# A change to a kernel

A Trainium2 kernel in raw Bass. Each change is traced through the code before it is run; then its result is given, and at the end why.

## The inputs

From the reference program:

~~~python
kernel_name = 'mk_adaln_d1_jaxref_r8_2e1a45'
~~~

The reference program's inputs, by name, type and shape:

~~~text
L0_attn_hidden_states: float32 [1, 1024, 512]
L0_attn_w_qkv: float32 [512, 6144]
L0_attn_w_o: float32 [4096, 512]
L0_ffn_gate_qweight: int32 [64, 1376]
L0_ffn_gate_scales: float16 [4, 1376]
L0_ffn_gate_zeros: int32 [4, 172]
L0_ffn_up_qweight: int32 [64, 1376]
L0_ffn_up_scales: float16 [4, 1376]
L0_ffn_up_zeros: int32 [4, 172]
L0_ffn_down_qweight: int32 [172, 512]
L0_ffn_down_scales: float16 [11, 512]
L0_ffn_down_zeros: int32 [11, 64]
L0_c: float32 [1, 512]
L0_wmod: float32 [512, 3072]
~~~

## The kernel

This version passes the check below. Parts that the changes do not touch are left out, as marked.

~~~python
import numpy as np
import concourse.bass as bass
from concourse import mybir
F32 = mybir.dt.float32
F32R = mybir.dt.float32r
F16 = mybir.dt.float16
I32 = mybir.dt.int32
ALU = mybir.AluOpType
ACT = mybir.ActivationFunctionType
P = 128
S = 1024
H = 512
NH, NKV, D = 32, 8, 128
G = NH // NKV
NT = S // P
KT = H // P
HALF = 512
INTER = 1376
PACK = 8
NC_FULL, C_LAST = INTER // P, INTER % P
NCH = NC_FULL + 1
ROWS = P // PACK
MASKED = 1.0e30
EPS = 1e-5
PAIRS = NKV // 2
# ... lines 26 to 48 stand in the diff
for _u, (_k, _hd, _g) in enumerate(USES):
# ... lines 50 to 56 stand in the diff
def block_index(hd, i, s):
# ... lines 58 to 64 stand in the diff
def slots(i):
    return range(i + 1 + LAG)
def uses_of(unit):
    return sorted({f[2] for f in FILL.get(unit, [])}) if unit else []
def next_unit(hd, i):
# ... lines 70 to 78 stand in the diff
        size = int(np.prod(shape[1:])) * mybir.dt.size(dtype)
        where = at[0] if offset is None else offset
        if offset is None:
            at[0] += (size + 31) // 32 * 32
        return nc.alloc_sbuf_tensor_at(name, shape, dtype, offset=where)
# ... lines 84 to 87 left out
    mod_cols = place("mod_cols", [P, 4, KT], F32)
    stats = place("stats", [P, NT, 6], F32)
    moments = place("moments", [P, NT, 2], F32)
    std = place("std", [P, NT], F32)
    rstd = place("rstd", [P, NT], F32)
    eps_col = place("eps_col", [P, 1], F32)
    silu_c = place("silu_c", [P, KT], F32)
# ... lines 95 to 101 left out
    probs = place("probs", [P, 2, G, S], F32)
# ... lines 103 to 114 left out
    sdist = place("sdist", [P, S], F32)
# ... lines 116 to 121 left out
    inv = place("inv", [P, 2, G], F32)
# ... lines 123 to 129 stand in the diff
    silu_b = place("silu_b", [P, KT, P], F32)
    g_tmp = place("g_tmp", [P, 2, H], F32)
    at[0] = base
    wmod2 = place("wmod2", [P, 3, KT, H], F32, base)
    silu_b2 = place("silu_b2", [P, KT, P], F32, base + 3 * KT * H * 4)
    t_hi = place("t_hi", [P, NCH, S], F32R)
# ... lines 136 to 142 stand in the diff
    at[0] = ring_at
# ... lines 144 to 148 left out
    wf = place("wf", [P, 2, KT * P], F32)
# ... lines 150 to 152 left out
    o16 = place("o16", [P, 2, H], F16)
# ... lines 154 to 160 stand in the diff
    zd = place("zd", [P, 2, H // PACK], I32)
    d_hi = place("d_hi", [P, 2, H], F32R)
# ... lines 163 to 173 stand in the diff
    waits_passed = sem("waits_passed")
    x_in_sem = [sem(f"x_loaded{t}") for t in range(NT)]
    c_loaded = sem("c_loaded")
    consts_loaded = sem("consts_loaded")
    mod_loaded = [sem(f"mod_loaded{m}") for m in range(6)]
    silu_step = sem("silu_step")
    silu_exp = sem("silu_exp")
    silu_ready = sem("silu_ready")
    mod_done = sem("mod_done")
    cols_ready = sem("cols_ready")
    gate_a_ready = sem("gate_a_ready")
    gate_row = sem("gate_row")
    gate_step = sem("gate_step")
    stat_step = sem("stat_step")
    var_ready = sem("var_ready")
    std_ready = sem("std_ready")
    xn_ready = sem("xn_ready")
    xn_moved = sem("xn_moved")
    ln_f_done = sem("ln_f_done")
    h_hi_done = sem("h_hi_done")
    h_lo_dve = sem("h_lo_dve")
    h_lo_pool = sem("h_lo_pool")
    w_loaded = [sem(f"w_loaded{i}") for i in range(RING)]
    w_hi_done = sem("w_hi_done")
    w_ready = sem("w_ready")
# ... lines 199 to 205 left out
    proj_split = sem("proj_split")
    s_done = sem("s_done")
    s_biased = sem("s_biased")
# ... lines 209 to 214 left out
    pt_split = sem("pt_split")
    pv_done = sem("pv_done")
    o_hi_done = sem("o_hi_done")
    o_split = sem("o_split")
    y_done = sem("y_done")
    x_added = sem("x_added")
    shifts_loaded = sem("shifts_loaded")
    gu_loaded = [sem(f"gu_loaded{i}") for i in range(2)]
    dq_step = sem("dq_step")
    wf_ready = sem("wf_ready")
    wf_hi = sem("wf_hi")
    wf_split = sem("wf_split")
# ... lines 227 to 230 left out
    act_ready = sem("act_ready")
    act_hi = sem("act_hi")
    act_split = sem("act_split")
    d_loaded = [sem(f"d_loaded{i}") for i in range(2)]
    d_used = sem("d_used")
    y2_done = sem("y2_done")
# ... lines 237 to 243 stand in the diff
    def use_columns(u, it):
        kind, hd, g = USES[u]
        if kind == "q":
# ... lines 247 to 253 stand in the diff
        @block.sync
        def _(sp):
# ... lines 256 to 314 left out
            for c in range(NCH):
                if c >= 2:
                    sp.wait_ge(wf_ready, 4 + 2 * NCH + (c - 1))
# ... lines 318 to 336 stand in the diff
                    pool.tensor_tensor(wo_raw[:, g, :], wo_raw[:, g, :], gate_a[:, :], ALU.mult
# ... lines 338 to 363 left out
                for hd in range(2):
                    for i in range(NT):
                        nxt = next_unit(hd, i)
                        if nxt:
                            for g in range(G):
                                normalise(*nxt, g)
                            for u in uses_of(next_unit(*nxt)):
# ... lines 371 to 377 stand in the diff
                                   wf[:, m, 0:KT * width].rearrange("p (k n) -> p k n", k=KT),
                                   r32(gu_hi[:, par, m, :, 0:width]), ALU.subtract).then_inc(wf_split, 1)
            def lo_activation(n, c, half, width):
                pool.wait_ge(act_hi, n + 1)
# ... lines 382 to 418 stand in the diff
                    nc.scalar.activation(ln_f[:, k % LNF, :], ps[:, LN_BANK(half, f), :], ACT.Identity,
                                         scale=mod_cols[:, scale_col, f:f + 1],
                                         bias=mod_cols[:, bias_col, f:f + 1]).then_inc(ln_f_done, 1)
            layer_norm(0, 0, 1, ln_f)
            with act.Fori(0, PAIRS) as it:
# ... lines 424 to 430 stand in the diff
                                                   scale=consts[:, 0, hd, n:n + 1])
                    elif kind == "k":
# ... lines 433 to 437 left out
                def exponential(hd, i, g):
                    n = (hd * NT + i) * G + g
                    act.wait_ge(shift_ready, it * (UNITS * G) + (n + 1))
                    rows = probs[:, i % 2, g, 0:(i + 1) * P]
                    nc.scalar.activation(rows, rows, ACT.Exp, scale=consts[:, 2, hd, g:g + 1],
# ... lines 443 to 452 stand in the diff
                        waiting = []
                        for s in slots(i):
                            if s <= i:
                                b = block_index(hd, i, s)
                                act.wait_ge(t_done, it * BLOCKS + (b + 2))
                                act.wait_ge(pv_done, it * BLOCKS + (b + 1))
                                nc.scalar.activation(pt_hi[:, b % PT, :], ps[:, T_BANK + b % 2, :], ACT.Copy
# ... lines 460 to 471 stand in the diff
                            act.wait_ge(y_done, it * UNITS + hd * NT + 1)
# ... lines 473 to 476 left out
                        n = hd * NT + i
# ... lines 478 to 484 stand in the diff
                    act.wait_ge(up_done, n // 2 * 2 - 2)
                nc.scalar.activation(gu_hi[:, par, m, :, 0:width],
                                     wf[:, m, 0:KT * width].rearrange("p (k n) -> p k n", k=KT), ACT.Copy
                                     ).then_inc(wf_hi, 1)
            def ffn_chunk(c, par, width, following):
                for half in range(2):
                    n = c * 2 + half
                    act.wait_ge(gate_done, n + 1)
                    if n >= 1:
                        act.wait_ge(silu_done, n)
                    nc.scalar.activation(sig[0:width, :], ps[0:width, 2 * (n % 4), :], ACT.Sigmoid
                                         ).then_inc(sig_done, 1)
# ... lines 497 to 516 stand in the diff
                    act.wait_ge(fin_step, t - 1)
                nc.scalar.activation(o16[:, t % 2, :], ps[:, t, :], ACT.Copy).then_inc(o16_done, 1)
        @block.vector
        def _(dve):
# ... lines 521 to 535 left out
            dve.tensor_copy(silu_b[:, :, :], silu_c[:, :].unsqueeze(2).to_broadcast([P, KT, P])
# ... lines 537 to 548 stand in the diff
                dve.wait_ge(gate_step, count + 1)
                dve.tensor_scalar(size, size, 0.25, None, ALU.max).then_inc(gate_step, 1)
                dve.tensor_scalar(value, value, 0.0, 2.0, ALU.is_ge, ALU.mult).then_inc(gate_step, 1)
                dve.wait_ge(gate_step, count + 3)
                dve.scalar_tensor_tensor(out=gate, in0=value, scalar=-1.0, in1=size, op0=ALU.add,
# ... lines 554 to 562 stand in the diff
                for f in range(KT):
# ... lines 564 to 583 stand in the diff
            dve.wait_ge(gate_step, 2)
            dve.sem_inc(cols_ready, 1)
# ... lines 586 to 595 left out
            with dve.Fori(0, PAIRS) as it:
# ... lines 597 to 603 stand in the diff
                                                       scalar=consts[:, 0, hd, n:n + 1],
                                                       in1=r32(q_hi[:, n, tok]), op0=ALU.mult, op1=ALU.subtract)
                    elif kind == "k":
                        ins = dve.tensor_tensor(k_lo[:, tok], bank, r32(k_hi[:, tok]), ALU.subtract)
                    else:
                        ins = dve.tensor_tensor(v_lo[:, :, n, :],
                                                bank[:, 0:2 * D].rearrange("p (a d) -> p a d", a=2),
                                                r32(v_hi[:, :, n, :]), ALU.subtract)
                    ins.then_inc(proj_split, 1)
                def bias_and_minimum(hd, i, g, blocks_before):
                    n = (hd * NT + i) * G + g
# ... lines 615 to 626 stand in the diff
                                      consts[:, 1, hd, g:g + 1], ALU.mult).then_inc(shift_ready, 1)
                def invert(hd, i, g):
                    dve.wait_ge(exp_done, it * (UNITS * G) + ((hd * NT + i) * G + g + 1))
                    dve.reciprocal(inv[:, i % 2, g:g + 1], rowsum[:, i % 2, g:g + 1]).then_inc(inv_ready, 1)
                def add_product(n):
# ... lines 632 to 635 left out
                    dve.wait_ge(y_done, it * UNITS + (n + 2))
                    dve.tensor_tensor(x[:, i, :], ps[:, M_BANK, :], x[:, i, :], ALU.add).then_inc(x_added, 1)
# ... lines 638 to 649 stand in the diff
                        waiting, exps = [], []
                        for s in slots(i):
                            if s <= i:
                                b = block_index(hd, i, s)
# ... lines 654 to 662 stand in the diff
                                    bias_and_minimum(*nxt, g, block_index(hd, i, 0))
# ... lines 664 to 669 stand in the diff
                                add_product(NT - 1)
                        for g in waiting:
# ... lines 672 to 679 left out
                        dve.wait_ge(o_hi_done, it * UNITS + (n + 1))
# ... lines 681 to 704 stand in the diff
                n_dq[0] += 1
                dve.wait_ge(loaded, count)
# ... lines 707 to 725 left out
                dve.scalar_tensor_tensor(out=w[0:rows, 0:size].rearrange("p (k n) -> p k n", k=groups),
# ... lines 727 to 739 stand in the diff
                    dve.wait_ge(sig_done, n + 1)
                    if n >= 1:
                        dve.wait_ge(act_ready, n)
                    dve.tensor_tensor(act1[0:width, :], ps[0:width, 2 * (n % 4), :], sig[0:width, :], ALU.mult
                                      ).then_inc(silu_done, 1)
                    dve.wait_ge(silu_done, n + 1)
                    dve.wait_ge(up_done, n + 1)
                    if n >= 2:
# ... lines 748 to 776 stand in the diff
            pe.sem_inc(t_done, 1)
            pe.sem_inc(pv_done, PT)
            pe.sem_inc(y_done, 1)
            def products(out_ap, terms, done=None):
                for n, (l_hi, l_lo, r_hi, r_lo) in enumerate(terms):
                    pe.matmul(out_ap, l_hi, r_hi, start=(n == 0), stop=False)
                    pe.matmul(out_ap, l_hi, r_lo, start=False, stop=False)
                    ins = pe.matmul(out_ap, l_lo, r_hi, start=False, stop=(n == len(terms) - 1))
                return ins
# ... lines 786 to 799 left out
            def transpose_rows(n, half, xn):
                for t in range(half * 4, half * 4 + 4):
# ... lines 802 to 808 stand in the diff
                for k in (half * KT + KT - 2, half * KT + KT - 1):
                    pe.wait_ge(*h_lo_done(n, k))
# ... lines 811 to 814 left out
            pe.wait_ge(cols_ready, 1)
# ... lines 816 to 834 stand in the diff
# ... lines 835 to 843 left out
                    ins.then_inc(proj_done, 1)
                def score(hd, i, g):
# ... lines 846 to 864 stand in the diff
                        ins = pe.transpose(ps[:, T_BANK + b % 2, g * P:(g + 1) * P],
# ... lines 866 to 879 left out
                def output_product(n, groups_before):
                    pe.wait_ge(o_split, it * UNITS + (n + 2))
                    pe.wait_ge(wo_ready, it * (2 * G) + ((n // NT + 1) * G + 1))
                    pe.wait_ge(x_added, it * UNITS + (n + 1))
                    pe.wait_ge(proj_split, it * NG + (groups_before + 1))
# ... lines 885 to 897 stand in the diff
                        nxt = next_unit(hd, i)
# ... lines 899 to 913 stand in the diff
# ... lines 914 to 920 left out
            pe.wait_ge(cols_ready, 2)
            pe.wait_ge(gate_row, 2)
# ... lines 923 to 929 stand in the diff
                    if c == 0:
                        wait_h(1, half)
# ... lines 932 to 955 stand in the diff
# ... lines 956 to 992 left out
~~~

## The check

Each version is built for the chip and then run in the instruction-level simulator with its race detector on. The run must end, and the outputs must be finite and agree with the reference within bounds. A version can fail by a data race, a semaphore race, a deadlock, NaN or inf, wrong values, a read of memory that it has not written, or a refusal by the build. The simulator fills memory that was never written with NaN and refuses most reads of bytes that still belong to an earlier tile.

## Change 1, to the kernel above

~~~diff
--- before.py
+++ after.py
@@ -26,23 +26,32 @@
 UNITS = 2 * NT
 BLOCKS = NT * (NT + 1)
 A, B = 0, 1
-USES = ([("k", A, 0), ("v", A, 0), ("v", B, 0)] + [("q", A, g) for g in range(G)]
+GATE_BANK = 3
+T_BANK, O_BANK, M_BANK = 4, 6, 7
+USES = ([("k", A, 0)] + [("q", A, g) for g in range(G)] + [("v", A, 0), ("v", B, 0)]
         + [("q", A, g) for g in range(G)] + [("q", B, g) for g in range(G)] + [("k", B, 0)]
         + [("q", B, g) for g in range(G)])
 NU = len(USES)
 RING = 4
 LAG = 2
+NORM_PARTS = [[slice(0, 4), slice(4, 8)], [slice(0, 8)]]
+NORM_PARTS_BEFORE = [0, 2]
+FINB = 4
+XNB = 4
 LNF = 4
 PT = 3
 USE_QA1, USE_QB0, USE_KB, USE_QB1 = 7, 11, 15, 16
-HEAD_GROUPS = ([("k", A, 0, h) for h in range(2)] + [("v", A, t, 0) for t in range(NT)]
-               + [("q", A, g, 0) for g in range(G)])
+HEAD_GROUPS = ([("k", A, 0, 0)] + [("q", A, g, 0) for g in range(G - 1)] + [("k", A, 0, 1), ("q", A, G - 1, 0)]
+               + [("v", A, t, 0) for t in range(NT)])
+HEAD_USES = [0, 1, 2, 3, 0, 4] + [5] * NT
+HEAD_BANKS = (4, 5, 6)
+SCORES_AFTER = [6, 7, 9, 10]
 FILL = {}
 for _i in range(G):
     FILL[(A, _i)] = [(0, ("q", A, _i, 1), USE_QA1 + _i)]
     FILL[(A, G + _i)] = [(0, ("q", B, _i, 0), USE_QB0 + _i)]
     FILL[(B, _i)] = [(0, ("q", B, _i, 1), USE_QB1 + _i)]
-FILL[(A, NT - 1)] += [(1, ("k", B, 0, 0), USE_KB), (2, ("k", B, 0, 1), USE_KB)]
+FILL[(A, NT - 1)] += [(2, ("k", B, 0, 0), USE_KB), (4, ("k", B, 0, 1), USE_KB)]
 GROUPS = HEAD_GROUPS + [f[1] for hd in range(2) for i in range(NT) for f in FILL.get((hd, i), [])]
 NG = len(GROUPS)
 LAST_GROUP = []
@@ -50,7 +59,7 @@
     _of = [n for n, (k, hd, m, half) in enumerate(GROUPS)
            if k == _k and (k == "v" or hd == _hd) and (k != "q" or m == _g)]
     if _k == "q":
-        _of = [_of[0 if _u in range(3, USE_QA1) or _u in range(USE_QB0, USE_KB) else 1]]
+        _of = [_of[0 if _u < USE_QA1 or _u in range(USE_QB0, USE_KB) else 1]]
     LAST_GROUP.append(max(_of))
 def group_index(kind, hd, n, half):
     return GROUPS.index((kind, hd, n, half))
@@ -58,7 +67,7 @@
     return hd * (BLOCKS // 2) + i * (i + 1) // 2 + s
 def score_slots(hd, i):
     if hd == A and i == NT - 1:
-        return [3, 4, 5, 6]
+        return [5, 6, 7, 7]
     return {0: [0, 0, 1, 1], 1: [0, 0, 1, 2], 4: [0, 1, 3, 4], 5: [0, 1, 3, 4], 6: [0, 2, 3, 5]}.get(i, [0, 1, 2, 3])
 def wo_slot(hd, i):
     return i + 1
@@ -70,9 +79,10 @@
     if i + 1 < NT:
         return hd, i + 1
     return (B, 0) if hd == A else None
-def score_banks(i):
-    n = (i + 1) * P
-    return [max(256, min(n, 512))] + ([max(256, n - 512)] if n > 512 else [])
+def group_bank(n):
+    return HEAD_BANKS[n % len(HEAD_BANKS)] if n < len(HEAD_GROUPS) else M_BANK
+def score_width(i):
+    return (i + 1) * P if i < 4 else (i + 1) * P // 2
 def build(nc, x_in, w_qkv, w_o, qw, sc, zr, c_in, w_mod, sqrt_dist, head_table, ident_in, shift_in, out):
     at = [((nc.sbuf_base if not callable(nc.sbuf_base) else nc.sbuf_base()) + 63) // 64 * 64]
     def place(name, shape, dtype, offset=None):
@@ -123,7 +133,7 @@
     assert at[0] <= (nc.sbuf_usable_end() if callable(nc.sbuf_usable_end) else nc.sbuf_usable_end), at[0]
     at[0] = base
     wmod = place("wmod", [P, 3, KT, H], F32)
-    xn = place("xn", [P, 2, H], F32)
+    xn = place("xn", [P, XNB, H], F32)
     ln_f = place("ln_f", [P, LNF, HALF], F32)
     c_col = place("c_col", [P, KT], F32)
     c_tmp = place("c_tmp", [P, 3, KT], F32)
@@ -136,7 +146,8 @@
     t_lo = place("t_lo", [P, NCH, S], F32R)
     ln_f2_at = at[0] - LNF * HALF * 4
     ln_f2 = place("ln_f2", [P, LNF, HALF], F32, ln_f2_at)
-    xn2 = place("xn2", [P, 2, H], F32, ln_f2_at - 2 * H * 4)
+    xn2 = place("xn2", [P, XNB, H], F32, ln_f2_at - XNB * H * 4)
+    gu_at = at[0]
     gu_hi = place("gu_hi", [P, 2, 2, KT, P], F32R)
     gu_lo = place("gu_lo", [P, 2, 2, KT, P], F32R)
     assert at[0] <= ring_at
@@ -154,7 +165,6 @@
     assert at[0] <= wo_raw_at
     at[0] = wo_raw_at
     q4 = place("q4", [P, 2, 2, KT, P], I32)
-    act2_at = at[0]
     act2 = place("act2", [P, 2, HALF], F32)
     qd = place("qd", [P, 2, H], I32)
     sd = place("sd", [P, 2, H], F16)
@@ -163,11 +173,9 @@
     d_lo = place("d_lo", [P, 2, H], F32R)
     gate_b = place("gate_b", [P, H], F32)
     gate_size = place("gate_size", [P, H], F32)
-    fin = place("fin", [P, 2, H], F32, act2_at)
+    fin = place("fin", [P, FINB, H], F32, gu_at)
     assert at[0] <= (nc.sbuf_usable_end() if callable(nc.sbuf_usable_end) else nc.sbuf_usable_end), at[0]
     ps = nc.alloc_psum_tensor("ps", [P, 8, 512], F32)
-    GATE_BANK = 3
-    T_BANK, O_BANK, M_BANK = 4, 6, 7
     def r32(ap):
         return ap.bitcast(F32)
     sem = lambda name: nc.alloc_semaphore(name)
@@ -237,7 +245,7 @@
     o16_done = sem("o16_done")
     fin_step = sem("fin_step")
     fin_ready = sem("fin_ready")
-    out_stored = [sem(f"out_stored{i}") for i in range(2)]
+    out_stored = [sem(f"out_stored{i}") for i in range(FINB)]
     def alone(eng):
         eng.sem_inc(waits_passed, 1)
     W3 = w_qkv.rearrange("(k p) n -> p k n", p=P)
@@ -247,7 +255,9 @@
             return it * (2 * G * D) + (hd * G + g) * D
         return it * (2 * D) + (NH * D + (NKV * D if kind == "v" else 0) + hd * D)
     def h_lo_done(n, k):
-        return (h_lo_pool if k % 2 else h_lo_dve), n * KT + k // 2 + 1
+        if n == 0:
+            return h_lo_dve, k + 1
+        return (h_lo_pool, k // 2 + 1) if k % 2 else (h_lo_dve, 2 * KT + k // 2 + 1)
     LN_BANK = lambda half, f: half * KT + f
     block = nc.Block()
     with block:
@@ -318,19 +328,18 @@
                 load_down(c)
             for t in range(NT):
                 sp.wait_ge(fin_ready, t + 1)
-                sp.dma_start(out[t * P:(t + 1) * P, :], fin[:, t % 2, :]).then_inc(out_stored[t % 2], 16)
-            for i in range(2):
-                sp.wait_ge(out_stored[i], 16 * (NT // 2))
+                sp.dma_start(out[t * P:(t + 1) * P, :], fin[:, t % FINB, :]).then_inc(out_stored[t % FINB], 16)
+            for i in range(FINB):
+                sp.wait_ge(out_stored[i], 16 * (NT // FINB))
         @block.gpsimd
         def _(pool):
             pool.sem_inc(w_ready, RING)
-            def layer_norm(n, ln_f):
-                for k in range(1, 2 * KT, 2):
+            def layer_norm(n, ln_f, half):
+                for k in range(half * KT + 1, (half + 1) * KT, 2):
                     tok, f = slice(k // KT * HALF, (k // KT + 1) * HALF), k % KT
                     pool.wait_ge(h_hi_done, n * 2 * KT + k + 1)
                     pool.tensor_tensor(h_lo[:, f, tok], ln_f[:, k % LNF, :], r32(h_hi[:, f, tok]),
                                        ALU.subtract).then_inc(h_lo_pool, 1)
-            layer_norm(0, ln_f)
             with pool.Fori(0, PAIRS) as it:
                 def scale_wo(hd, g):
                     pool.wait_ge(wo_loaded, it * 32 + (hd + 1) * 16)
@@ -371,7 +380,6 @@
                                 split_use(u)
                         if hd == A and i >= G:
                             scale_wo(B, i - G)
-            layer_norm(1, ln_f2)
             def lo_weights(n, m, par, width):
                 pool.wait_ge(wf_hi, n + 1)
                 pool.tensor_tensor(gu_lo[:, par, m, :, 0:width],
@@ -382,37 +390,48 @@
                 tok = slice(half * HALF, (half + 1) * HALF)
                 pool.tensor_tensor(t_lo[0:width, c, tok], act2[0:width, half, :], r32(t_hi[0:width, c, tok]),
                                    ALU.subtract).then_inc(act_split, 1)
+            for half in range(2):
+                lo_weights(half, half, 0, P)
+                layer_norm(1, ln_f2, half)
             def ffn_chunk(c, par, width, following):
                 if following:
                     for m in range(2):
                         lo_weights((c + 1) * 2 + m, m, 1 - par, following)
+                else:
+                    lo_down(0)
                 for half in range(2):
                     lo_activation(c * 2 + half, c, half, width)
-            for m in range(2):
-                lo_weights(m, m, 0, P)
-            for c in range(NC_FULL):
-                ffn_chunk(c, c % 2, P, P if c + 1 < NC_FULL else C_LAST)
-            ffn_chunk(NC_FULL, 0, C_LAST, 0)
-            for c in range(NCH):
+            def lo_down(c):
                 n = P if c < NC_FULL else C_LAST
                 pool.wait_ge(wf_hi, 2 * NCH + c + 1)
                 pool.tensor_tensor(d_lo[0:n, c % 2, :], wf[0:n, c % 2, :], r32(d_hi[0:n, c % 2, :]),
                                    ALU.subtract).then_inc(wf_split, 1)
+            for c in range(NC_FULL):
+                ffn_chunk(c, c % 2, P, P if c + 1 < NC_FULL else C_LAST)
+            ffn_chunk(NC_FULL, 0, C_LAST, 0)
+            for c in range(1, NCH):
+                lo_down(c)
         @block.scalar
         def _(act):
             act.dma_start(c_col[:, :], c_in).then_inc(c_loaded, 16)
             wm = w_mod.rearrange("(k p) (m n) -> p m k n", p=P, m=6)
-            for j, m in enumerate((1, 0, 2)):
+            for j, m in enumerate((1, 0)):
                 act.dma_start(wmod[:, j, :, :], wm[:, m, :, :]).then_inc(mod_loaded[m], 16)
             act.wait_ge(c_loaded, 16)
             nc.scalar.activation(c_tmp[:, 0, :], c_col[:, :], ACT.Exp, scale=-1.0).then_inc(silu_exp, 1)
-            def layer_norm(n, scale_col, bias_col, ln_f):
-                act.wait_ge(var_ready, n + 1)
-                nc.scalar.activation(std[:, :], moments[:, :, 1], ACT.Sqrt, bias=eps_col[:, 0:1]
-                                     ).then_inc(std_ready, 1)
-                act.wait_ge(cols_ready, n + 1)
+            act.wait_ge(x_in_sem[NT - 1], 16)
+            act.dma_start(wmod[:, 2, :, :], wm[:, 2, :, :]).then_inc(mod_loaded[2], 16)
+            def layer_norm(n, scale_col, bias_col, ln_f, between=(None, None)):
+                for tiles in NORM_PARTS[n]:
+                    act.wait_ge(var_ready, NORM_PARTS_BEFORE[n] + NORM_PARTS[n].index(tiles) + 1)
+                    nc.scalar.activation(std[:, tiles], moments[:, tiles, 1], ACT.Sqrt, bias=eps_col[:, 0:1]
+                                         ).then_inc(std_ready, 1)
                 for k in range(2 * KT):
                     half, f = k // KT, k % KT
+                    if f == 0 and between[half]:
+                        between[half]()
+                    if k == 0:
+                        act.wait_ge(cols_ready, n + 1)
                     act.wait_ge(xn_moved, n * NT + (half + 1) * (NT // 2))
                     if k >= LNF:
                         act.wait_ge(*h_lo_done(n, k - LNF))
@@ -424,7 +443,7 @@
                 def project_hi(kind, hd, n, half):
                     G_i = group_index(kind, hd, n, half)
                     act.wait_ge(proj_done, it * NG + (G_i + 2))
-                    bank = ps[:, G_i % 4 if G_i < len(HEAD_GROUPS) else M_BANK, :]
+                    bank = ps[:, group_bank(G_i), :]
                     tok = slice(half * HALF, (half + 1) * HALF)
                     if kind == "q":
                         ins = nc.scalar.activation(q_hi[:, n, tok], bank, ACT.Copy,
@@ -443,10 +462,10 @@
                                          bias=shift[:, i % 2, g:g + 1],
                                          accum_out=rowsum[:, i % 2, g:g + 1]).then_inc(exp_done, 1)
                 act.wait_ge(head_consts, it + 1)
-                for grp in HEAD_GROUPS:
+                for j, grp in enumerate(HEAD_GROUPS):
                     project_hi(*grp)
-                for g in range(G):
-                    exponential(A, 0, g)
+                    if j - 1 in SCORES_AFTER:
+                        exponential(A, 0, SCORES_AFTER.index(j - 1))
                 for hd in range(2):
                     for i in range(NT):
                         nxt = next_unit(hd, i)
@@ -460,12 +479,10 @@
                                                      ).then_inc(pt_hi_done, 1)
                             for g in waiting:
                                 exponential(*nxt, g)
-                            waiting = []
+                            waiting = [g for g in range(G) if nxt and score_slots(hd, i)[g] == s]
                             for slot, grp, _u in FILL.get((hd, i), []):
                                 if slot == s:
                                     project_hi(*grp)
-                            if nxt:
-                                waiting = [g for g in range(G) if score_slots(hd, i)[g] == s]
                         for g in waiting:
                             exponential(*nxt, g)
                         if i == 0:
@@ -478,7 +495,6 @@
                         act.wait_ge(pv_done, it * BLOCKS + (block_index(hd, i, i) + 1 + PT))
                         act.wait_ge(y_done, it * UNITS + (n + 1))
                         nc.scalar.activation(o_hi[:, :], ps[:, O_BANK, :], ACT.Copy).then_inc(o_hi_done, 1)
-            layer_norm(1, 2, 3, ln_f2)
             def hi_weights(n, m, par, width):
                 act.wait_ge(wf_ready, n + 5)
                 if n >= 4:
@@ -497,20 +513,23 @@
                     if half == 0 and following:
                         for m in range(2):
                             hi_weights((c + 1) * 2 + m, m, 1 - par, following)
+                    elif half == 0:
+                        hi_down(0)
                     act.wait_ge(act_ready, n + 1)
                     nc.scalar.activation(t_hi[0:width, c, half * HALF:(half + 1) * HALF],
                                          act2[0:width, half, :], ACT.Copy).then_inc(act_hi, 1)
-            for m in range(2):
-                hi_weights(m, m, 0, P)
-            for c in range(NC_FULL):
-                ffn_chunk(c, c % 2, P, P if c + 1 < NC_FULL else C_LAST)
-            ffn_chunk(NC_FULL, 0, C_LAST, 0)
-            for c in range(NCH):
+            def hi_down(c):
                 n = P if c < NC_FULL else C_LAST
                 act.wait_ge(wf_ready, 4 + 2 * NCH + c + 1)
                 if c >= 2:
                     act.wait_ge(d_used, c - 1)
                 nc.scalar.activation(d_hi[0:n, c % 2, :], wf[0:n, c % 2, :], ACT.Copy).then_inc(wf_hi, 1)
+            layer_norm(1, 2, 3, ln_f2, (lambda: hi_weights(0, 0, 0, P), lambda: hi_weights(1, 1, 0, P)))
+            for c in range(NC_FULL):
+                ffn_chunk(c, c % 2, P, P if c + 1 < NC_FULL else C_LAST)
+            ffn_chunk(NC_FULL, 0, C_LAST, 0)
+            for c in range(1, NCH):
+                hi_down(c)
             for t in range(NT):
                 act.wait_ge(y2_done, t + 1)
                 if t >= 2:
@@ -537,12 +556,14 @@
                             ).then_inc(silu_ready, 1)
             def statistics(t):
                 dve.bn_stats(stats[:, t, :], x[:, t, :]).then_inc(stat_step, 1)
-            def aggregate(count):
+            def aggregate(tiles, count):
                 dve.wait_ge(stat_step, count)
-                for t in range(NT):
+                for t in range(tiles.start, tiles.stop):
                     dve.bn_aggr(moments[:, t, :], stats[:, t, :]).then_inc(stat_step, 1)
-                dve.wait_ge(stat_step, count + NT)
+                count += tiles.stop - tiles.start
+                dve.wait_ge(stat_step, count)
                 dve.sem_inc(var_ready, 1)
+                return count
             def clamp(gate, size, value, count):
                 dve.scalar_tensor_tensor(out=size, in0=value, scalar=-1.0, in1=value, op0=ALU.mult, op1=ALU.max
                                          ).then_inc(gate_step, 1)
@@ -554,9 +575,9 @@
                                          op1=ALU.mult).then_inc(gate_step, 1)
             def normalise_rows(n, half, xn):
                 for t in range(half * 4, half * 4 + 4):
-                    if t >= 2:
-                        dve.wait_ge(xn_moved, n * NT + t - 1)
-                    dve.tensor_scalar(xn[:, t % 2, :], x[:, t, :], moments[:, t, 0:1], rstd[:, t:t + 1],
+                    if t >= XNB:
+                        dve.wait_ge(xn_moved, n * NT + t - XNB + 1)
+                    dve.tensor_scalar(xn[:, t % XNB, :], x[:, t, :], moments[:, t, 0:1], rstd[:, t:t + 1],
                                       ALU.subtract, ALU.mult).then_inc(xn_ready, 1)
             def split_rows(n, half, ln_f):
                 tok = slice(half * HALF, (half + 1) * HALF)
@@ -564,20 +585,25 @@
                     k = half * KT + f
                     dve.wait_ge(ln_f_done, n * 2 * KT + k + 1)
                     dve.tensor_copy(h_hi[:, f, tok], ln_f[:, k % LNF, :]).then_inc(h_hi_done, 1)
-                    if k % 2 == 0:
+                    if n == 0 or k % 2 == 0:
                         dve.wait_ge(h_hi_done, n * 2 * KT + k + 1)
                         dve.tensor_tensor(h_lo[:, f, tok], ln_f[:, k % LNF, :], r32(h_hi[:, f, tok]),
                                           ALU.subtract).then_inc(h_lo_dve, 1)
-            def inverse_std(n, count):
-                dve.wait_ge(std_ready, n + 1)
-                dve.reciprocal(rstd[:, :], std[:, :]).then_inc(stat_step, 1)
-                dve.wait_ge(stat_step, count)
-            for t in range(NT):
-                dve.wait_ge(x_in_sem[t], 16)
-                statistics(t)
-            aggregate(NT)
-            inverse_std(0, 2 * NT + 1)
-            normalise_rows(0, 0, xn)
+            def inverse_std(tiles, part, count):
+                dve.wait_ge(std_ready, part + 1)
+                dve.reciprocal(rstd[:, tiles], std[:, tiles]).then_inc(stat_step, 1)
+                dve.wait_ge(stat_step, count + 1)
+                return count + 1
+            count = 0
+            for half in range(2):
+                tiles = NORM_PARTS[0][half]
+                for t in range(tiles.start, tiles.stop):
+                    dve.wait_ge(x_in_sem[t], 16)
+                    statistics(t)
+                count = aggregate(tiles, count + 4)
+                count = inverse_std(tiles, half, count)
+                if half == 0:
+                    normalise_rows(0, 0, xn)
             dve.wait_ge(mod_done, 1)
             dve.tensor_scalar(mod_cols[:, 0, :], ps[:, 4, 0:KT], 1.0, None, ALU.add).then_inc(gate_step, 1)
             dve.tensor_copy(mod_cols[:, 1, :], ps[:, 4, KT:2 * KT]).then_inc(gate_step, 1)
@@ -597,7 +623,7 @@
                 def project_lo(kind, hd, n, half):
                     G_i = group_index(kind, hd, n, half)
                     dve.wait_ge(proj_hi, it * NG + (G_i + 1))
-                    bank = ps[:, G_i % 4 if G_i < len(HEAD_GROUPS) else M_BANK, :]
+                    bank = ps[:, group_bank(G_i), :]
                     tok = slice(half * HALF, (half + 1) * HALF)
                     if kind == "q":
                         ins = dve.scalar_tensor_tensor(out=q_lo[:, n, tok], in0=bank,
@@ -615,12 +641,13 @@
                     dve.wait_ge(s_done, it * (UNITS * G) + (n + 1))
                     dve.wait_ge(t_done, it * BLOCKS + (blocks_before + 1))
                     alone(dve)
-                    w = (i + 1) * P
-                    bank = 2 * (g % 2)
+                    w, wb = (i + 1) * P, score_width(i)
+                    nb, bank = w // wb, 2 * (g % 2)
                     dve.tensor_tensor_reduce(
-                        out=probs[:, i % 2, g, 0:w],
-                        in0=ps[:, bank:bank + 2, :].rearrange("p b n -> p (b n)")[:, 0:w],
-                        in1=sdist[:, S - w:S], scale=1.0, scalar=3.0e38, op0=ALU.add, op1=ALU.min,
+                        out=probs[:, i % 2, g, 0:w].rearrange("p (b n) -> p b n", b=nb),
+                        in0=ps[:, bank:bank + nb, 0:wb],
+                        in1=sdist[:, S - w:S].rearrange("p (b n) -> p b n", b=nb),
+                        scale=1.0, scalar=3.0e38, op0=ALU.add, op1=ALU.min,
                         accum_out=low[:, i % 2, g:g + 1]).then_inc(s_biased, 1)
                     dve.wait_ge(s_biased, it * (UNITS * G) + (n + 3))
                     dve.tensor_tensor(shift[:, i % 2, g:g + 1], low[:, i % 2, g:g + 1],
@@ -638,12 +665,12 @@
                 dve.tensor_copy(consts[:, :, :, :], table[:, bass.ds(it, 1), :, :, :].rearrange(
                     "p a c h g -> p (a c) h g")).then_inc(head_consts, 1)
                 dve.wait_ge(head_consts, it + 1)
-                for grp in HEAD_GROUPS:
+                for j, grp in enumerate(HEAD_GROUPS):
                     project_lo(*grp)
-                for g in range(G):
-                    bias_and_minimum(A, 0, g, 0)
-                for g in range(G):
-                    invert(A, 0, g)
+                    if j in SCORES_AFTER:
+                        bias_and_minimum(A, 0, SCORES_AFTER.index(j), 0)
+                    if j - 2 in SCORES_AFTER:
+                        invert(A, 0, SCORES_AFTER.index(j - 2))
                 for hd in range(2):
                     for i in range(NT):
                         nxt = next_unit(hd, i)
@@ -654,9 +681,6 @@
                                 dve.wait_ge(pt_hi_done, it * BLOCKS + (b + 1))
                                 dve.tensor_tensor(pt_lo[:, b % PT, :], ps[:, T_BANK + b % 2, :],
                                                   r32(pt_hi[:, b % PT, :]), ALU.subtract).then_inc(pt_split, 1)
-                            for slot, grp, _u in FILL.get((hd, i), []):
-                                if slot == s:
-                                    project_lo(*grp)
                             if nxt:
                                 fresh = [g for g in range(G) if score_slots(hd, i)[g] == s]
                                 for g in fresh:
@@ -664,6 +688,9 @@
                                 for g in waiting:
                                     invert(*nxt, g)
                                 waiting = fresh
+                            for slot, grp, _u in FILL.get((hd, i), []):
+                                if slot == s:
+                                    project_lo(*grp)
                             if s == wo_slot(hd, i) and i > 0:
                                 add_product(hd * NT + i - 1)
                             elif s == wo_slot(hd, i) and hd == B:
@@ -681,24 +708,6 @@
                         dve.tensor_tensor(o_lo[:, :], ps[:, O_BANK, :], r32(o_hi[:, :]), ALU.subtract
                                           ).then_inc(o_split, 1)
                 add_product(UNITS - 1)
-            dve.wait_ge(x_added, PAIRS * UNITS + 1)
-            statistics(NT - 1)
-            total = 2 * NT + 1 + PAIRS * (NT - 1) + 1
-            aggregate(total)
-            inverse_std(1, total + NT + 1)
-            dve.tensor_copy(silu_b2[:, :, :], silu_c[:, :].unsqueeze(2).to_broadcast([P, KT, P])
-                            ).then_inc(silu_ready, 1)
-            normalise_rows(1, 0, xn2)
-            dve.wait_ge(mod_done, 3)
-            dve.tensor_scalar(mod_cols[:, 2, :], ps[:, T_BANK, 0:KT], 1.0, None, ALU.add).then_inc(gate_step, 1)
-            dve.tensor_copy(mod_cols[:, 3, :], ps[:, T_BANK, KT:2 * KT]).then_inc(gate_step, 1)
-            dve.wait_ge(gate_step, 8)
-            dve.sem_inc(cols_ready, 1)
-            dve.wait_ge(mod_done, 4)
-            dve.tensor_copy(gate_b[:, :], ps[:, T_BANK + 1, :]).then_inc(gate_row, 1)
-            normalise_rows(1, 1, xn2)
-            split_rows(1, 0, ln_f2)
-            dve.wait_ge(shifts_loaded, 16)
             def dequantise(n, q, z, s, w, groups, rows, loaded, count, buffer_free):
                 width = q.shape[-1]
                 k = n_dq[0]
@@ -727,13 +736,33 @@
                                          in0=dif[0:rows, 0:size].rearrange("p (k n) -> p k n", k=groups),
                                          scalar=-1.0, in1=s, op0=ALU.add, op1=ALU.mult).then_inc(wf_ready, 1)
             n_dq = [0]
-            def dequantise_gu(c, par, width):
-                for m in range(2):
+            def dequantise_gu(c, par, width, which=(0, 1)):
+                for m in which:
                     n = 2 * c + m
                     dequantise(n, q4[:, par, m, :, 0:width], z4[:, par, m, :, 0:width // PACK],
                                s4[:, par, m, :, 0:width], wf[:, m, :], KT, P, gu_loaded[par],
                                (c // 2 + 1) * 16 * 2 * (KT + 2),
                                (lambda: dve.wait_ge(wf_split, n - 1)) if n >= 2 else None)
+            dve.wait_ge(x_added, PAIRS * UNITS + 1)
+            statistics(NT - 1)
+            count = aggregate(slice(0, NT), count + PAIRS * (NT - 1) + 1)
+            inverse_std(slice(0, NT), 2, count)
+            normalise_rows(1, 0, xn2)
+            dve.tensor_copy(silu_b2[:, :, :], silu_c[:, :].unsqueeze(2).to_broadcast([P, KT, P])
+                            ).then_inc(silu_ready, 1)
+            dve.wait_ge(shifts_loaded, 16)
+            dequantise_gu(0, 0, P, (0,))
+            dve.wait_ge(mod_done, 3)
+            dve.tensor_scalar(mod_cols[:, 2, :], ps[:, T_BANK, 0:KT], 1.0, None, ALU.add).then_inc(gate_step, 1)
+            dve.tensor_copy(mod_cols[:, 3, :], ps[:, T_BANK, KT:2 * KT]).then_inc(gate_step, 1)
+            dve.wait_ge(gate_step, 8)
+            dve.sem_inc(cols_ready, 1)
+            dequantise_gu(0, 0, P, (1,))
+            split_rows(1, 0, ln_f2)
+            dve.wait_ge(mod_done, 4)
+            dve.tensor_copy(gate_b[:, :], ps[:, T_BANK + 1, :]).then_inc(gate_row, 1)
+            normalise_rows(1, 1, xn2)
+            split_rows(1, 1, ln_f2)
             def ffn_chunk(c, par, width, following):
                 for half in range(2):
                     n = c * 2 + half
@@ -748,29 +777,28 @@
                         dve.wait_ge(act_split, n - 1)
                     dve.tensor_tensor(act2[0:width, half, :], ps[0:width, 2 * (n % 4) + 1, :],
                                       act1[0:width, :], ALU.mult).then_inc(act_ready, 1)
-            dequantise_gu(0, 0, P)
-            split_rows(1, 1, ln_f2)
+            def dequantise_down(c):
+                n = P if c < NC_FULL else C_LAST
+                dequantise(2 * NCH + c, qd[0:n, c % 2, :].unsqueeze(1), zd[0:n, c % 2, :].unsqueeze(1),
+                           sd[0:n, c % 2, :].unsqueeze(1), wf[:, c % 2, :], 1, n, d_loaded[c % 2],
+                           (c // 2 + 1) * 48, lambda: dve.wait_ge(wf_split, 2 * NCH + c - 1))
             for c in range(NCH):
-                width = P if c < NC_FULL else C_LAST
                 if c + 1 < NCH:
                     dequantise_gu(c + 1, (c + 1) % 2, P if c + 1 < NC_FULL else C_LAST)
-                ffn_chunk(c, c % 2, width, 0)
-            for c in range(NCH):
-                n = P if c < NC_FULL else C_LAST
-                def free(c=c):
-                    dve.wait_ge(wf_split, 2 * NCH + c - 1)
-                dequantise(2 * NCH + c, qd[0:n, c % 2, :].unsqueeze(1), zd[0:n, c % 2, :].unsqueeze(1),
-                           sd[0:n, c % 2, :].unsqueeze(1), wf[:, c % 2, :], 1, n, d_loaded[c % 2],
-                           (c // 2 + 1) * 48, free)
+                else:
+                    dequantise_down(0)
+                ffn_chunk(c, c % 2, P if c < NC_FULL else C_LAST, 0)
+            for c in range(1, NCH):
+                dequantise_down(c)
             clamp(gate_b[:, :], gate_size[:, :], gate_b[:, :], 8)
             dve.wait_ge(gate_step, 12)
             for t in range(NT):
                 dve.wait_ge(o16_done, t + 1)
-                if t >= 2:
-                    dve.wait_ge(out_stored[t % 2], 16 * (t // 2))
-                dve.tensor_tensor(fin[:, t % 2, :], o16[:, t % 2, :], gate_b[:, :], ALU.mult).then_inc(fin_step, 1)
+                if t >= FINB:
+                    dve.wait_ge(out_stored[t % FINB], 16 * (t // FINB))
+                dve.tensor_tensor(fin[:, t % FINB, :], o16[:, t % 2, :], gate_b[:, :], ALU.mult).then_inc(fin_step, 1)
                 dve.wait_ge(fin_step, t + 1)
-                dve.tensor_tensor(fin[:, t % 2, :], fin[:, t % 2, :], x[:, t, :], ALU.add).then_inc(fin_ready, 1)
+                dve.tensor_tensor(fin[:, t % FINB, :], fin[:, t % FINB, :], x[:, t, :], ALU.add).then_inc(fin_ready, 1)
         @block.tensor
         def _(pe):
             pe.sem_inc(proj_done, 1)
@@ -802,7 +830,7 @@
                     pe.wait_ge(xn_ready, n * NT + t + 1)
                     for f in range(KT):
                         c = (t % 4) * P
-                        ins = pe.transpose(ps[:, LN_BANK(half, f), c:c + P], xn[:, t % 2, f * P:(f + 1) * P],
+                        ins = pe.transpose(ps[:, LN_BANK(half, f), c:c + P], xn[:, t % XNB, f * P:(f + 1) * P],
                                            ident[:, :])
                     ins.then_inc(xn_moved, 1)
             def wait_h(n, half):
@@ -816,19 +844,21 @@
             transpose_rows(0, 1, xn)
             wait_h(0, 0)
             modulation_rows(wmod, 2, GATE_BANK, silu_b)
-            wait_h(0, 1)
-            pe.wait_ge(gate_row, 1)
             with pe.Fori(0, PAIRS) as it:
                 def project(kind, hd, n, half, use):
                     G_i = group_index(kind, hd, n, half)
                     in_head = G_i < len(HEAD_GROUPS)
-                    if in_head and G_i < 4:
-                        pe.wait_ge(s_biased, it * (UNITS * G) + (1 + G_i // 2))
+                    if G_i < 3:
+                        pe.wait_ge(ln_f_done, group_bank(G_i) + 1)
+                    if in_head and G_i < 2:
+                        pe.wait_ge(pt_split, it * BLOCKS + 2)
+                    elif in_head and G_i < 3:
+                        pe.wait_ge(o_split, it * UNITS + 1)
                     elif in_head:
-                        pe.wait_ge(proj_split, it * NG + (G_i - 4 + 2))
+                        pe.wait_ge(proj_split, it * NG + (G_i - 3 + 2))
                     else:
                         pe.wait_ge(proj_split, it * NG + (G_i + 1))
-                    bank = ps[:, G_i % 4 if in_head else M_BANK, :]
+                    bank = ps[:, group_bank(G_i), :]
                     tok = slice(half * HALF, (half + 1) * HALF)
                     slot = use % RING
                     if kind == "v":
@@ -846,19 +876,20 @@
                     n = (hd * NT + i) * G + g
                     half = i // 4
                     need = max(group_index("q", hd, g, half), group_index("k", hd, 0, 1))
-                    if n == 0 or n == 1:
-                        need = len(HEAD_GROUPS) - 1
                     pe.wait_ge(proj_split, it * NG + (need + 2))
                     pe.wait_ge(s_biased, it * (UNITS * G) + (n + 1))
                     lo = slice(i * P, (i + 1) * P)
-                    for b, width in enumerate(score_banks(i)):
-                        keys = slice(b * 512, b * 512 + width)
-                        ins = products(ps[:, 2 * (g % 2) + b, 0:width],
+                    wb = score_width(i)
+                    for b in range((i + 1) * P // wb):
+                        keys = slice(b * wb, b * wb + max(wb, 256))
+                        ins = products(ps[:, 2 * (g % 2) + b, 0:max(wb, 256)],
                                        [(q_hi[:, g, lo], q_lo[:, g, lo], k_hi[:, keys], k_lo[:, keys])])
                     ins.then_inc(s_done, 1)
                 def transpose_block(hd, i, s):
                     b = block_index(hd, i, s)
                     pe.wait_ge(pt_split, it * BLOCKS + (b + 1))
+                    if b < 2:
+                        pe.wait_ge(proj_split, it * NG + (len(HEAD_GROUPS) + 1))
                     for g in range(G):
                         if s == 0:
                             pe.wait_ge(normed, it * (UNITS * G) + ((hd * NT + i) * G + g + 1))
@@ -885,13 +916,13 @@
                     cols = [slice(g * P, (g + 1) * P) for g in range(G)]
                     products(ps[:, M_BANK, :], [(o_hi[:, cols[g]], o_lo[:, cols[g]], wo_hi[:, g, :], wo_lo[:, g, :])
                                                 for g in range(G)]).then_inc(y_done, 1)
-                done = 0
-                u_of = [0, 0] + [1] * NT + [3, 4, 5, 6]
+                done = len(HEAD_GROUPS)
                 for j, grp in enumerate(HEAD_GROUPS):
-                    project(*grp, u_of[j])
-                    done += 1
-                for g in range(G):
-                    score(A, 0, g)
+                    if grp == ("k", A, 0, 1):
+                        wait_h(0, 1)
+                    project(*grp, HEAD_USES[j])
+                    if j in SCORES_AFTER:
+                        score(A, 0, SCORES_AFTER.index(j))
                 for hd in range(2):
                     for i in range(NT):
                         n = hd * NT + i
@@ -899,15 +930,15 @@
                         for s in slots(i):
                             if s <= i:
                                 transpose_block(hd, i, s)
+                            if nxt:
+                                for g in range(G):
+                                    if score_slots(hd, i)[g] == s:
+                                        score(*nxt, g)
                             for slot, grp, use in FILL.get((hd, i), []):
                                 if slot == s:
                                     pe.wait_ge(x_added, it * UNITS + max(n, 1))
                                     project(*grp, use)
                                     done += 1
-                            if nxt:
-                                for g in range(G):
-                                    if score_slots(hd, i)[g] == s:
-                                        score(*nxt, g)
                             if s == wo_slot(hd, i) and n > 0:
                                 output_product(n - 1, done)
                             if s >= LAG:
@@ -923,7 +954,6 @@
             transpose_rows(1, 1, xn2)
             for c in range(NCH):
                 width, par = (P if c < NC_FULL else C_LAST), c % 2
-                pe.wait_ge(wf_split, 2 * c + 2)
                 for half in range(2):
                     n = 2 * c + half
                     tok = slice(half * HALF, (half + 1) * HALF)
@@ -932,24 +962,30 @@
                     if n >= 4:
                         pe.wait_ge(act_ready, n - 3)
                     for m, done in ((0, gate_done), (1, up_done)):
+                        pe.wait_ge(wf_split, 2 * c + m + 1)
                         products(ps[0:width, 2 * (n % 4) + m, :],
                                  [(gu_hi[:, par, m, k, 0:width], gu_lo[:, par, m, k, 0:width],
                                    h_hi[:, k, tok], h_lo[:, k, tok]) for k in range(KT)]).then_inc(done, 1)
-            pe.wait_ge(act_ready, 2 * NCH)
+            def down(c, t):
+                rows, par = (P if c < NC_FULL else C_LAST), c % 2
+                tok = slice(t * P, (t + 1) * P)
+                l1, l2, r1, r2 = t_hi[0:rows, c, tok], t_lo[0:rows, c, tok], d_hi[0:rows, par, :], d_lo[0:rows, par, :]
+                pe.matmul(ps[:, t, :], l1, r1, start=(c == 0), stop=False)
+                pe.matmul(ps[:, t, :], l1, r2, start=False, stop=False)
+                return pe.matmul(ps[:, t, :], l2, r1, start=False, stop=(c == NCH - 1))
+            pe.wait_ge(act_ready, 2 * NCH - 2)
+            for c in range(NCH - 2):
+                pe.wait_ge(wf_split, 2 * NCH + c + 1)
+                for t in (4, 5, 6, 7, 0, 1, 2, 3):
+                    if c == 0 and t == 0:
+                        pe.wait_ge(act_ready, 2 * NCH)
+                    ins = down(c, t)
+                ins.then_inc(d_used, 1)
+            pe.wait_ge(wf_split, 3 * NCH)
             pe.wait_ge(act_split, 2 * NCH)
-            for c in range(NCH):
-                rows, par = (P if c < NC_FULL else C_LAST), c % 2
-                pe.wait_ge(wf_split, 2 * NCH + c + 1)
-                for t in range(NT):
-                    tok = slice(t * P, (t + 1) * P)
-                    l1, l2, r1, r2 = t_hi[0:rows, c, tok], t_lo[0:rows, c, tok], d_hi[0:rows, par, :], d_lo[0:rows, par, :]
-                    pe.matmul(ps[:, t, :], l1, r1, start=(c == 0), stop=False)
-                    pe.matmul(ps[:, t, :], l1, r2, start=False, stop=False)
-                    ins = pe.matmul(ps[:, t, :], l2, r1, start=False, stop=(c == NCH - 1))
-                    if c == NCH - 1:
-                        ins.then_inc(y2_done, 1)
-                if c < NCH - 1:
-                    ins.then_inc(d_used, 1)
+            for t in range(NT):
+                down(NCH - 2, t)
+                down(NCH - 1, t).then_inc(y2_done, 1)
 def kernel(**inputs):
     import numpy as _np
     import concourse.bacc as _bacc
~~~

### Trace

1. Hunks in order.
 - Constants: GATE_BANK, T_BANK, O_BANK and M_BANK move up. USES becomes k, q0..q3, vA, vB. HEAD_GROUPS has 14 entries in banks 4, 5, 6. SCORES_AFTER is [6, 7, 9, 10]. The FILL slots of (A,7) become 2 and 4, and its score slots [5, 6, 7, 7].
 - Helpers: score_banks becomes score_width.
 - Space: xn and xn2 get 4 slots. fin gets 4 slots at gu_at.
 - h_lo_done: norm 0 is all on Vector.
 - SP: out_stored has 4 semaphores.
 - Pool: layer_norm(0) goes, layer_norm(1) interleaves with lo_weights, lo_down(0) moves early.
 - Scalar: the wmod 2 load waits on x; Sqrt runs in parts; hi_weights and hi_down move; exponentials go into the head.
 - Vector: statistics in parts, score bias in the head, fill after bias, first dequantisation early.
 - PE: head waits, score layout, down projection reordered.

2. Weight ring. HEAD_USES is 0, 1, 2, 3, 0, 4, then 5 eight times. Slots (use % 4) are 0, 1, 2, 3, 0, 0, 1. Does use 4 overwrite slot 0 while k half 1 needs it? LAST_GROUP[0] is 4 (k half 1), and use 4 is first read by group 5, so the order holds. Uses 5 and 6 (v) fall in slots 1 and 2, adjacent as uses 1 and 2 were before. `_u < USE_QA1` picks the first-half q group for uses 1..4, as intended.

3. Head banks. Groups 0, 1, 2 take banks 4, 5, 6, which held LN_BANK(1, 0..2). `pe.wait_ge(ln_f_done, group_bank(G_i) + 1)` needs 5, 6, 7, the ends of k=4, 5, 6, so those reads are complete. On later trips pt_split `it*BLOCKS+2` frees T banks and o_split `it*UNITS+1` frees bank 6. From group 3, proj_split G_i-1 with one initial count means group G_i-3 is split. Blocks 0 and 1 wait for 15, meaning all 14 head groups, before banks 4 and 5 are transposed into. The first PV product follows block 0, so bank 6 is free too.

4. wait_h(0,1) now stands before group 4. Groups 0..3 read tokens 0..511, covered by wait_h(0,0); group 5 is also first half; v follows group 4. The dropped gate_row wait guards bank 3. Scores for i<4 touch only banks 0 and 2. Bank 3 is first written at i=4, after many s_biased counts from Vector, whose gate read came earlier in its strict FIFO. That closes.

5. Head deadlock. Score g0 after group 6 needs proj_split 6, group 4 split. g1 follows group 7. g2 after group 9 needs s_biased 3, that is g0 biased. Vector does that after project_lo(6), before project_lo(7). Project 9 needs proj_split 8, project 10 needs 9, both met without g2. Score g3 needs s_biased 4, given after project_lo(7). Scalar runs exp g0 after project_hi(7), Vector inverts at j=8. No cycle.

6. Score layout. i=4: width 320, two parts at banks 0 and 1; keys 0:320 and 320:640. i=7: 512 twice. i=0: 256 keys computed, 128 read. The Vector read is `ps[:, bank:bank+nb, 0:wb]`, with out and sdist split into the same nb by wb shape. Values match.

7. Slot loop. All three engines now place score, bias or exponential before fill. In (A,7), k B half 1 is at slot 4 and scores start at slot 5. In (A,3), g3 scores at slot 3 after the slot 0 fill; g0 at slot 0 needs a group from unit 0. M_BANK: a fill in unit n waits x_added `max(n,1)`, which covers the product issued in unit n-1; output_product waits for `done`, starting at 14.

8. Norm counters. Vector: 4, 8, 9, then 13, 17, 18. Before the second norm 18+28+1=47, then 55, 56. var_ready goes 1, 2, 3 and Scalar waits 1, 2, 3; std_ready likewise. h_lo_dve ends norm 0 at 8; norm 1 even k waits 8+k//2+1, up to 12; Pool waits reach 4. xn reuse at t=4 waits xn_moved 1, which is slot 0 moved; in norm 1 it waits 9.

9. Second norm order. Vector normalises four rows with no wait, writes silu_b2, dequantises m=0, waits mod_done 3, raises cols_ready, dequantises m=1, splits half 0. Scalar: Sqrt, hi_weights(0), cols_ready 2, half 0, hi_weights(1), half 1. Pool alternates alike. PE waits gate_row 2 before transposes of half 1 into banks 4..7; Vector gives it after split_rows(1,0), which needs only half 0. No cycle.

10. Overlays. xn2 spans base+73728 to base+81920 and ln_f2 base+81920 to base+90112, both in late t_lo chunks. fin takes 8192 bytes, the size of gu_hi, and is written only after o16_done, hence after the last matmul. A question stays open: prelude ln_f overlays loop tiles. It is not traced here whether Scalar can write k_hi or q_hi of groups 0..3 while Vector still reads ln_f for k=4..7, now that the wait for h_lo moved to group 4. Whether those bytes coincide depends on placements left out, so no fault can be stated. The same holds for Pool entering its loop without layer_norm(0).

11. Down projection. NCH=11. act_ready 20 means n=19 wrote act2 after waiting act_split 18, so t_lo and t_hi of chunks 0..8 are complete, exactly the range(NCH-2). Banks 4..7 belong to n=18, 19, finished; banks 0..3 to n=20, 21, guarded by act_ready 22 at t=0. wf_split 23 is lo_down(0). d_used reaches 9; hi_down(10) needs 9. The last two chunks wait wf_split 33 and act_split 22, and sit in slots 1 and 0. dequantise_down(0) waits wf_split 21, the last read of wf slot 0. hi_down(0) waits wf_ready 27, met before ffn_chunk(10) on Vector.

12. Output. fin slot t%4 waits out_stored 16*(t//4); at t=4 that is 16, one store. The final wait is 32 each, two stores per slot.

13. Weighing. No printed line gives a certain fault. The riskiest new access is PE writing banks 4..6 in the head, closed by the ln_f_done wait. The remaining doubt is a data race over the ln_f overlay. The forecast is a pass.

Verdict before the run: it passes the check (chance of passing: 66 in 100).

### Result

The version passed the check.

## Why change 1 passed

A near version failed with a data race:

~~~text
PsumBankConflict: PSUM bank conflict (core 0): PE WRITE(ps) and the earlier Activation READ(ps) both use PSUM bank 4, partitions 0-31, and nothing orders them: the earlier instruction is Activation instruction #12 and engine PE is only synchronized with Activation instructions through #11.
Prior Instruction I-1197 : ACT Activation wait:S[h_lo_dve]>=1 out=[dt.float32@ln_f_87_set:[[2048, 128], [1, 512]]] in=[dt.float32@ps_set+2048:[[4096, 128], [1, 512]], dt.float32@mod_cols_53_set+4:[[16, 128], [1, 1]], dt.float32@mod_cols_53_set:[[16, 128], [1, 1]], 0] func=ActivationFunctionType.Identity  update:S[ln_f_done]++1
[cut]
~~~

From that version to this one (the hunks that bear on the fault; 7 others are left out):

~~~diff
--- before.py
+++ after.py
@@ -848,4 +849,6 @@
                     G_i = group_index(kind, hd, n, half)
                     in_head = G_i < len(HEAD_GROUPS)
+                    if G_i < 3:
+                        pe.wait_ge(ln_f_done, group_bank(G_i) + 1)
                     if in_head and G_i < 2:
                         pe.wait_ge(pt_split, it * BLOCKS + 2)
~~~

The change puts the first head groups in `HEAD_BANKS = (4, 5, 6)`, which the first layer norm uses for its second half through `LN_BANK`. PE now enters the loop with `wait_h(0, 0)` behind it, but `wait_h(0, 1)` comes only before `("k", A, 0, 1)`. The first half's wait proves Scalar's reads only for k=0 to 3.

The added `pe.wait_ge(ln_f_done, group_bank(G_i) + 1)` asks for 5, 6 and 7. Those are the ends of Scalar's reads of banks 4, 5 and 6.

The near version lacks this wait. Its message names a PE write and Activation #12's read of bank 4. The read waits `S[h_lo_dve]>=1`, hence k=4, at `ps_set+2048` (4 × 512). PE was synchronized only through #11, hence k=3. The PE write is not named; group 0's product is the likely one. The 7 other hunks are not printed; they are marked above as not bearing on the fault.

Bank 7 is covered by `wait_h(0, 1)`, which precedes any fill.

The deciding rule is in the message and the Trainium skill's PSUM page: two engines must be ordered on one bank and quadrant, reads included. The near version on a chip: not run.

The trace in hindsight. The forecast was right. Step 3 decided it, with waits 5, 6 and 7 for k=4, 5 and 6, and step 13 named the same access.

Step 10 is false in "written only after o16_done, hence after the last matmul". The first `fin` write needs `o16_done` 1, which follows `y2_done` 1, so matmuls for t=1 to 7 may remain. They read `t_hi`, `t_lo`, `d_hi` and `d_lo`, not the `gu_hi` bytes, so the reuse still holds.

The pass settles, for the simulator, step 10's doubts about the `ln_f` overlay and about Pool without `layer_norm(0)`. Step 2 on ring loads and step 4 on Vector's gate read rested partly on left-out lines. Recounting the other steps' counters found no further error.

To carry over. When a change reassigns PSUM banks and moves a broad wait later, check for each bank's first new write that a remaining wait covers the previous phase's last read of that same bank by another engine.
